# Start-up reordering: input loads moved to one DMA queue, gate preparation deferred, and the value scaling moved earlier in the Vector slot

A Trainium2 kernel in raw Bass, reviewed for correctness before it was run.

## The reference

~~~python
import numpy as np
import jax
import jax.numpy as jnp
def _softmax(x, axis=-1):
    return jax.nn.softmax(x, axis=axis)
def _gelu(x):
    return jax.nn.gelu(x, approximate=True)
def _silu(x):
    return jax.nn.silu(x)
def _sigmoid(x):
    return jax.nn.sigmoid(x)
def _layernorm(x, axis=-1, eps=1e-05):
    m = jnp.mean(x, axis=axis, keepdims=True)
    v = jnp.var(x, axis=axis, keepdims=True)
    return (x - m) / jnp.sqrt(v + eps)
def _scatter_add(tgt, idx, src, axis=0):
    return tgt.at[idx].add(src)
def _segment_sum(src, seg, n):
    return jax.ops.segment_sum(src, seg, n)
kernel_name = 'mk_seq_postln_d1_jaxref_r8_2de4f1'
def setup_inputs(seed: int=0):
    np.random.seed(seed)
    _w = jnp.asarray
    def _L0_attn_setup():
        import jax, jax.numpy as jnp
        import numpy as np
        B, S, D = (8, 512, 128)
        H, DK, DV, L = (8, 64, 64, 32)
        key = jax.random.key(seed)
        ks = jax.random.split(key, 6)
        x = jax.random.normal(ks[0], (B, S, D), dtype=jnp.float32)
        sd = 1.0 / np.sqrt(D)
        Wq = jax.random.normal(ks[1], (D, H * DK), dtype=jnp.float32) * sd
        Wk = jax.random.normal(ks[2], (D, H * DK), dtype=jnp.float32) * sd
        Wv = jax.random.normal(ks[3], (D, H * DV), dtype=jnp.float32) * sd
        betas = jax.random.normal(ks[4], (1, H, 1, DV), dtype=jnp.float32)
        Wo = jax.random.normal(ks[5], (H * DV, D), dtype=jnp.float32) * (1.0 / np.sqrt(H * DV))
        return {'x': x, 'Wq': Wq, 'Wk': Wk, 'Wv': Wv, 'betas': betas, 'Wo': Wo}
    _L0_attn_in = _L0_attn_setup()
    def _L0_ffn_setup():
        import jax, jax.numpy as jnp
        import numpy as np
        B, S, H, F, E = (4, 256, 128, 512, 8)
        key = jax.random.key(seed)
        ks = jax.random.split(key, 8)
        s = 1.0 / np.sqrt(H)
        sf = 1.0 / np.sqrt(F)
        return {'x': jax.random.normal(ks[0], (B, S, H), jnp.float32), 'wr': jax.random.uniform(ks[1], (H, E), jnp.float32, -s, s), 'br': jax.random.uniform(ks[2], (E,), jnp.float32, -s, s), 'w1': jax.random.uniform(ks[3], (E, H, F), jnp.float32, -s, s), 'b1': jax.random.uniform(ks[4], (E, F), jnp.float32, -s, s), 'w2': jax.random.uniform(ks[5], (E, F, H), jnp.float32, -sf, sf), 'b2': jax.random.uniform(ks[6], (E, H), jnp.float32, -sf, sf)}
    _L0_ffn_in = _L0_ffn_setup()
    _d = {'L0_attn_x': _L0_attn_in['x'], 'L0_attn_Wq': _L0_attn_in['Wq'], 'L0_attn_Wk': _L0_attn_in['Wk'], 'L0_attn_Wv': _L0_attn_in['Wv'], 'L0_attn_betas': _L0_attn_in['betas'], 'L0_attn_Wo': _L0_attn_in['Wo'], 'L0_ffn_wr': _L0_ffn_in['wr'], 'L0_ffn_br': _L0_ffn_in['br'], 'L0_ffn_w1': _L0_ffn_in['w1'], 'L0_ffn_b1': _L0_ffn_in['b1'], 'L0_ffn_w2': _L0_ffn_in['w2'], 'L0_ffn_b2': _L0_ffn_in['b2']}
    _x0 = _d['L0_attn_x']
    _d['L0_attn_x'] = jax.random.normal(jax.random.fold_in(jax.random.key(seed), 1), (1, 2048, 128), dtype=_x0.dtype)
    del _x0
    return _d
def reference(L0_attn_x, L0_attn_Wq, L0_attn_Wk, L0_attn_Wv, L0_attn_betas, L0_attn_Wo, L0_ffn_wr, L0_ffn_br, L0_ffn_w1, L0_ffn_b1, L0_ffn_w2, L0_ffn_b2):
    def _L0_attn_ref(x, Wq, Wk, Wv, betas, Wo):
        import jax, jax.numpy as jnp
        import numpy as np
        B, S, D = (8, 512, 128)
        H, DK, DV, L = (8, 64, 64, 32)
        b, s, d = x.shape
        n_seq = s // L
        xs = x.reshape(b, n_seq, L, d)
        def proj(W, dh):
            p = xs @ W
            return p.reshape(b, n_seq, L, H, dh).transpose(1, 0, 3, 2, 4)
        q = proj(Wq, DK)
        k = proj(Wk, DK)
        v = proj(Wv, DV)
        scale = 1.0 / np.sqrt(DK)
        gate = jax.nn.sigmoid(betas)
        mem0 = jnp.zeros((b, H, DK, DV), dtype=x.dtype)
        z0 = jnp.ones((b, H, DK, 1), dtype=x.dtype) / DK
        def step(carry, inp):
            mem, z = carry
            q_s, k_s, v_s = inp
            sq = jax.nn.elu(q_s) + 1.0
            att_mem = sq @ mem / (sq @ z)
            sk = jax.nn.elu(k_s) + 1.0
            mem = mem + jnp.einsum('bhlk,bhlv->bhkv', sk, v_s)
            z = z + sk.sum(axis=-2, keepdims=True).transpose(0, 1, 3, 2)
            att_dot = jax.nn.softmax(jnp.einsum('bhik,bhjk->bhij', q_s, k_s) * scale, axis=-1)
            att = att_dot @ v_s
            att = gate * att_mem + (1.0 - gate) * att
            return ((mem, z), att)
        _, outs = jax.lax.scan(step, (mem0, z0), (q, k, v))
        out = outs.transpose(1, 0, 3, 2, 4).reshape(b, s, H * DV)
        return out @ Wo
    def _L0_ffn_ref(x, wr, br, w1, b1, w2, b2):
        import jax, jax.numpy as jnp
        import numpy as np
        B, S, H, F, E = (4, 256, 128, 512, 8)
        scores = jnp.einsum('bsh,he->bse', x, wr) + br
        expert_id = jnp.argmax(scores, axis=-1)
        h = jnp.einsum('bsh,ehf->ebsf', x, w1) + b1[:, None, None, :]
        h = jax.nn.gelu(h, approximate=False)
        y = jnp.einsum('ebsf,efh->ebsh', h, w2) + b2[:, None, None, :]
        one_hot = jax.nn.one_hot(expert_id, E, dtype=x.dtype)
        out = jnp.einsum('ebsh,bse->bsh', y, one_hot)
        return out
    x = L0_attn_x
    x = _layernorm(x + _L0_attn_ref(x, L0_attn_Wq, L0_attn_Wk, L0_attn_Wv, L0_attn_betas, L0_attn_Wo), axis=-1)
    x = _layernorm(x + _L0_ffn_ref(x, L0_ffn_wr, L0_ffn_br, L0_ffn_w1, L0_ffn_b1, L0_ffn_w2, L0_ffn_b2), axis=-1)
    return x
_drawn_inputs = setup_inputs
def setup_inputs(seed=0):
    import zlib
    import numpy as np
    out = dict(_drawn_inputs(seed))
    spreads = {}
    factors = {'L0_ffn_b1': 3.144}
    for name, (base, spread) in spreads.items():
        noise = np.random.default_rng([zlib.crc32(name.encode()), seed]).standard_normal(out[name].shape)
        drawn = base * np.exp(spread * noise) if base else spread * noise
        out[name] = jnp.asarray(drawn.astype(out[name].dtype))
    for name, factor in factors.items():
        out[name] = (out[name] * factor).astype(out[name].dtype)
    return out
~~~

## The kernel before

This version passed the check below.

Parts that the change does not touch are left out, as marked.

~~~python
from contextlib import ExitStack
import concourse.bass as bass
from concourse import mybir
ALU = mybir.AluOpType
ACT = mybir.ActivationFunctionType
AX_X = mybir.AxisListType.X
F32 = mybir.dt.float32
I32 = mybir.dt.int32
BF16 = mybir.dt.bfloat16
P = 128
EPS = 1e-5
def build_program(nc, x, wq, wk, wv, betas, wo, wr, br, w1, b1, w2, b2, out):
    _, S, D = x.shape
    H, DV = betas.shape[1], betas.shape[3]
    DK = wq.shape[1] // H
    L = 32
    E, _, F = w1.shape
    NT = S // P
    NP = H // 2
    HD = H * DV
    FC = F // P
    PL = P - L
    V1 = DV + 1
    NS = (S + E * (P - 1)) // P
    ROW = D + 1
    REGION = S
    DUMMY = E * REGION
    SCALE = 1.0 / float(DK) ** 0.5
    W1P = F + FC
    W2P = FC * D
    WARM = 6
    assert D == P and 2 * DK == P and DK == DV and P == 4 * L and HD == 512 and F == 512 and NT % 2 == 0
    assert S < 4096 and NS % 2 == 1
    routed = nc.dram_tensor("routed_rows", [DUMMY + P, ROW], F32).ap()
    with ExitStack() as ctx:
        def sb(name, shape, dt=F32):
            return ctx.enter_context(nc.sbuf_tensor(name, shape, dt))
        def sem(name):
            return ctx.enter_context(nc.semaphore(name))
# ... lines 40 to 110 left out
        bank = [ctx.enter_context(nc.psum_tensor(f"bank{i}", [P, 512], F32)) for i in range(8)]
        RB = 4 * P - E
        QB, KB, XB, AB, OB, TB = bank[0], bank[1], bank[2], bank[3:5], bank[5:7], bank[7]
# ... lines 114 to 135 left out
        def counted(eng, t, lo, hi):
            if isinstance(t, int):
                return lambda d: t + d + 1
            held = {d: eng.snap(t + (d + 1)) for d in range(lo, hi + 1)}
            return lambda d: held[d]
        def wait(eng, semaphore, value):
            if isinstance(value, int) and value <= 0:
                return
            eng.wait_ge(semaphore, value)
        def token_slots(eng, slot):
            for t in range(-1, 4):
                slot(t, t % 2, None)
            with eng.Fori(2, (NT - 2) // 2) as i:
                for u in range(2):
                    slot(eng.snap(i * 2 + u), u, i)
            for t in range(NT - 2, NT + 2):
                slot(t, t % 2, None)
        def tile_in(t, d):
            return not isinstance(t, int) or 0 <= t + d < NT
        def stored_value(t, u, i):
            if i is None:
                return 16 * ((t - 3) // 2 + 1)
            return i * 16 + (16 * u - 16)
# ... lines 159 to 162 left out
        def set_block(copy, b, u):
            q = (b + 3) % 4 * L
            return copy(pT[L * b:L * b + L, u, :, q:q + L], pblk[q:q + L, u, :, :])
        block = ctx.enter_context(nc.Block())
        @block.sync
        def _(sp):
            xv = x.rearrange("a (t p) d -> p (a t) d", p=P)
            xd = x_sb[:, :].rearrange("p (t d) -> p t d", d=D)
            def load_x(lo, hi, semaphore):
                sp.dma_start(xd[0:PL, lo:hi], xv[L:P, lo:hi]).then_inc(semaphore, 16)
                sp.dma_start(xd[PL:P, lo:hi], xv[0:L, lo:hi]).then_inc(semaphore, 16)
            load_x(0, 1, l_x0)
            sp.dma_start(wk_sb[:, :], wk).then_inc(l_wk, 16)
            sp.wait_ge(l_wq, 16)
            sp.wait_ge(l_wv, 16)
            load_x(1, NT, l_x)
            sp.dma_start(wo_sb[:, :, :], wo.rearrange("(c p) n -> p c n", p=P)).then_inc(l_late, 16)
            sp.dma_start(wr_sb[:, :], wr).then_inc(l_late, 16)
            sp.dma_start(br_bc[:, :], br.rearrange("(a e) -> a e", a=1).to_broadcast([P, E])).then_inc(l_late, 16)
            sp.dma_start(b1_rows[:, :], b1.rearrange("e (c p) -> (e c) p", p=P)).then_inc(l_late, 16)
            sp.dma_start(b2_sb[:, :], b2.rearrange("(a e) d -> a (e d)", a=1).to_broadcast([P, E * D])) \
                .then_inc(l_moe, 16)
            sp.dma_start(w1_v[:, :, 0:F], w1.rearrange("e h f -> h e f")).then_inc(l_moe, 16)
            for e in range(E):
                sp.dma_start(w2_v[:, e, 0:FC * D].rearrange("p (c n) -> p c n", c=FC),
                             w2[e].rearrange("(c p) n -> p c n", p=P)).then_inc(l_moe, 16)
            sp.wait_ge(filler, 2)
            for e in range(E):
                sp.dma_start(routed[e * REGION:(e + 1) * REGION, :].rearrange("(p j) c -> p (j c)", p=P).bitcast(I32),
                             fill[:, :, :].rearrange("p j c -> p (j c)")).then_inc(filled, 16)
            sp.dma_start(routed[DUMMY:DUMMY + P, :].bitcast(I32), fill[:, 0, :]).then_inc(filled, 16)
            sp.wait_ge(sched, 9)
            for k in range(NS):
                row = sp.value_load(row_i[0:1, k:k + 1], min_val=0, max_val=DUMMY)
                if k == 0:
                    sp.wait_ge(stored[0], 16 * (NT // 2))
                    sp.wait_ge(stored[1], 16 * (NT // 2))
                wait(sp, got[k % 4], turns(k - 4))
                sp.dma_start(xg[:, k * ROW:(k + 1) * ROW], routed[bass.ds(row, P), :]).then_inc(got[k % 4], 16)
        @block.gpsimd
        def _(pool):
# ... lines 204 to 222 left out
            def slot(t, u, i):
# ... lines 224 to 230 left out
                if tile_in(t, -1):
                    wait(pool, stored[w], stored_value(t, u, i))
                    nc.gpsimd.tensor_copy(x1[:, w, D:ROW].bitcast(I32), ids_i[:, bass.ds(t - 1, 1)])
                    pool.wait_ge(s["mv_ready"], n(-1))
                    nc.gpsimd.tensor_tensor(var[:, w, :], mv[:, w, 1:2], eps[:, :], ALU.add).then_inc(s["var_ready"], 1)
                    pool.wait_ge(s["var_ready"], n(-1))
                    nc.gpsimd.tensor_tensor(rstd[:, w, :], var[:, w, :], mhalf[:, :], ALU.pow) \
                        .then_inc(s["rstd_ready"], 1)
                if tile_in(t, -2):
                    pool.wait_ge(filled, 16 * (E + 1))
                    pool.wait_ge(s["slot_ready"], n(-2))
                    nc.gpsimd.indirect_dma_start(
                        out=routed, out_offset=bass.IndirectOffsetOnAxis(ap=place_i[:, u:u + 1], axis=0),
                        in_=x1[:, u, :], in_offset=None, bounds_check=DUMMY - 1, oob_is_err=False) \
                        .then_inc(stored[u], 16)
                    if not (isinstance(t, int) and t == NT + 1):
                        wait(pool, s["cum_ready"], n(-3))
                        wait(pool, s["rank_done"], n(-2))
                        nc.gpsimd.tensor_tensor(cum[:, :], cum[:, :], oh[:, u, :], ALU.add).then_inc(s["cum_ready"], 1)
                if tile_in(t, 1):
                    pool.wait_ge(s["v_ready"], n(1))
                    nc.gpsimd.tensor_tensor(vg[:, w, :, 0:DV], v[:, w, :].rearrange("p (h d) -> p h d", h=H),
                                            gate[:, :].rearrange("p (h d) -> p h d", h=H), ALU.mult) \
                        .then_inc(s["vg_ready"], 1)
            pool.wait_ge(c_id, 8)
            pool.wait_ge(c_dve1, 12)
            pool.wait_ge(g_dve, 3)
            token_slots(pool, slot)
            for k in range(NS + 1):
                u = k % 2
                if in_moe(k):
                    pool.wait_ge(m["ymv_ready"], k + 1)
                    nc.gpsimd.tensor_tensor(var[:, u, :], mv[:, u, 1:2], eps[:, :], ALU.add).then_inc(m["yvar_ready"], 1)
                    pool.wait_ge(m["yvar_ready"], k + 1)
                    nc.gpsimd.tensor_tensor(rstd[:, u, :], var[:, u, :], mhalf[:, :], ALU.pow) \
                        .then_inc(m["yrstd_ready"], 1)
                if in_moe(k - 1):
                    pool.wait_ge(m["ob_ready"], k)
                    nc.gpsimd.indirect_dma_start(
                        out=out.rearrange("a s d -> (a s) d"),
                        out_offset=bass.IndirectOffsetOnAxis(ap=xg[:, k * ROW - 1:k * ROW].bitcast(I32), axis=0),
                        in_=ob[:, (k - 1) % 4, :], in_offset=None, bounds_check=S - 1, oob_is_err=False) \
                        .then_inc(sent[(k - 1) % 4], 16)
            for j in range(4):
                pool.wait_ge(sent[j], turns(NS - 1 - (NS - 1 - j) % 4))
        @block.scalar
        def _(act):
            act.dma_start(wq_sb[:, :], wq).then_inc(l_wq, 16)
            act.dma_start(gate[:, :], betas.rearrange("a h b d -> (a b) (h d)").to_broadcast([P, HD])) \
                .then_inc(l_beta, 16)
            act.dma_start(wv_sb[:, :], wv).then_inc(l_wv, 16)
            act.wait_ge(c_pool, 1)
            nc.scalar.activation(q_exp[:, 0:1], ones[:, 0:1], ACT.Exp).then_inc(g_exp, 1)
            def slot(t, u, i):
                n = counted(act, t, -1, 1)
                w = 1 - u
                if tile_in(t, 0):
                    for g in range(2):
                        act.wait_ge(s[f"s{g}_done"], n(0))
                        sv = (QB, XB)[g][:, :].rearrange("p (h j) -> p h j", h=4)
                        for b in range(4):
                            r = slice(L * b, L * b + L)
                            c = (b + 1) % 4 * L
                            last = nc.scalar.activation(sl[r, u, g:H:2, :], sv[r, :, c:c + L], ACT.Copy)
                    last.then_inc(s["sl_ready"], 1)
                if tile_in(t, -1):
                    act.wait_ge(s["attT_done"], n(-1))
                    nc.scalar.activation(attT[:, w, :, :].rearrange("p c n -> p (c n)"), TB[:, :], ACT.Copy) \
                        .then_inc(s["attT_ready"], 1)
                if tile_in(t, 0):
                    act.wait_ge(s["sub_ready"], n(0))
                    nc.scalar.activation(pe_[:, u, :, :], sl[:, u, :, :], ACT.Exp, scale=SCALE) \
                        .then_inc(s["exp_ready"], 1)
                    act.wait_ge(s["skt_done"], n(0))
                    nc.scalar.activation(sk[:, u, :], KB[:, :], ACT.Copy).then_inc(s["sk_tok_ready"], 1)
                def take_v():
                    act.wait_ge(s["v_done"], n(1))
                    nc.scalar.activation(v[:, w, :], XB[:, :], ACT.Copy).then_inc(s["v_ready"], 1)
                if tile_in(t, 1):
                    if not tile_in(t, 0):
                        act.wait_ge(l_beta, 16)
                        nc.scalar.activation(gate[:, :], gate[:, :], ACT.Exp, scale=-1.0).then_inc(g_exp, 1)
                    act.wait_ge(s["xT_done"], n(1))
                    nc.scalar.activation(xT[:, w, L:L + P], XB[:, 0:P], ACT.Copy)
                    nc.scalar.activation(xT[:, w, 0:L], XB[:, PL:P], ACT.Copy).then_inc(s["xT_ready"], 1)
                    if tile_in(t, 0):
                        take_v()
                    act.wait_ge(s["q_done"], n(1))
                    nc.scalar.activation(qT[:, w, :, :].rearrange("p c n -> p (c n)"), QB[:, :], ACT.Copy)
                if tile_in(t, 0):
                    act.wait_ge(s["pblk_ready"], n(0))
                    for b in (2, 3):
                        last = set_block(lambda o, a: nc.scalar.activation(o, a, ACT.Copy), b, u)
                    last.then_inc(s["pT2_ready"], 1)
                if tile_in(t, 1):
                    nc.scalar.activation(q_exp[:, :], QB[:, :], ACT.Exp)
                    nc.scalar.activation(q_relu[:, :], QB[:, :], ACT.Relu).then_inc(s["q_ready"], 1)
                    act.wait_ge(s["k_done"], n(1))
                    nc.scalar.activation(kT[:, w, :, :].rearrange("p c n -> p (c n)"), KB[:, :], ACT.Copy) \
                        .then_inc(s["kt_ready"], 1)
                    if not tile_in(t, 0):
                        take_v()
                    nc.scalar.activation(k_exp[:, :], KB[:, :], ACT.Exp)
                    nc.scalar.activation(k_relu[:, :], KB[:, :], ACT.Relu).then_inc(s["k_ready"], 1)
                if tile_in(t, -1):
                    act.wait_ge(s["x1T_done"], n(-1))
                    nc.scalar.activation(x1T[:, w, :], TB[:, 0:P], ACT.Copy).then_inc(s["x1T_ready"], 1)
            token_slots(act, slot)
            nc.scalar.activation(q_exp[:, 0:1], ones[:, 0:1], ACT.Gelu)
            act.wait_ge(sched, 9)
            act.wait_ge(l_moe, 16 * (E + 2))
            act.wait_ge(b1_ready, 1)
            e = act.value_load(exp_i[0:1, 0:1], min_val=0, max_val=E - 1)
            for k in range(-2, NS):
                u, w = k % 2, 1 - k % 2
                if in_moe(k + 1):
                    act.wait_ge(m["xgt_done"], k + 2)
                    nc.scalar.activation(xgT[:, w, :], (XB, TB)[w][:, 0:P], ACT.Copy).then_inc(m["xgT_ready"], 1)
                if in_moe(k):
                    act.wait_ge(m["h_done"], k + 1)
                    wait(act, m["y_done"], k - 1)
                    for c in range(FC):
                        last = nc.scalar.activation(hT[:, u, c, :], bank[u][:, c * P:(c + 1) * P], ACT.Gelu,
                                                    bias=w1s[:, k % 3, F + c:F + c + 1])
                    last.then_inc(m["gelu_ready"], 1)
                if in_moe(k + 2):
                    wait(act, m["gelu_ready"], k)
                    nc.scalar.activation(w1s[:, (k + 2) % 3, :], w1_sb[:, bass.ds(e * W1P, W1P)], ACT.Copy) \
                        .then_inc(m["w1s_ready"], 1)
                if in_moe(k + 3):
                    e = act.value_load(exp_i[0:1, k + 3:k + 4], min_val=0, max_val=E - 1)
        @block.tensor
        def _(pe):
            def half(h):
                return slice(DK * (h % 2), DK * (h % 2) + DK)
            pe.wait_ge(c_id, 1)
            def keep_busy(bank_, times):
                for _ in range(times):
                    nc.tensor.matmul(bank_[:, 0:P], ident[:, :], ident[:, :], start=True, stop=True)
            keep_busy(TB, WARM)
            def slot(t, u, i):
                n = counted(pe, t, -3, 1)
                w = 1 - u
                filling = isinstance(t, int) and (t == 0 or t >= NT)
                def fill_in(*times):
                    if filling:
# ... lines 377 to 385 left out
                if tile_in(t, 0):
                    pe.wait_ge(s["kt_ready"], n(0))
                    pe.wait_ge(s["v_ready"], n(0))
                    for h in range(H):
                        p, g = h // 2, h % 2
# ... lines 391 to 394 left out
                if tile_in(t, -2):
                    pe.wait_ge(s["x1T_ready"], n(-2))
                    pe.wait_ge(s["mem_ready"], NT - 1 if isinstance(t, int) and t >= NT else n(-1))
                    nc.tensor.matmul(AB[1][:, RB:RB + E], x1T[:, u, :], wr_sb[:, :], start=True, stop=True) \
                        .then_inc(s["rt_done"], 1)
                fill_in(4, 4, 6)
                if tile_in(t, -1):
                    pe.wait_ge(s["att_ready"], n(-1))
                    for p in range(NP):
                        last = nc.tensor.transpose(TB[:, p * P:(p + 1) * P], att[:, w, p * P:(p + 1) * P], ident[:, :])
                    last.then_inc(s["attT_done"], 1)
                if tile_in(t, 0):
# ... lines 407 to 419 left out
                if tile_in(t, -1):
                    if isinstance(t, int) and t == 1:
                        pe.wait_ge(l_late, 64)
                    pe.wait_ge(s["attT_ready"], n(-1))
                    for p in range(NP):
                        last = nc.tensor.matmul(TB[:, 0:D], attT[:, w, p, :], wo_sb[:, p, :],
                                                start=(p == 0), stop=(p == NP - 1))
                    last.then_inc(s["wo_done"], 1)
                if tile_in(t, -2):
                    pe.wait_ge(s["oh_ready"], n(-2))
                    pe.wait_ge(s["a_ready"], NT if isinstance(t, int) and t >= NT else n(0))
                    wait(pe, s["cum_ready"], n(-3))
                    nc.tensor.matmul(AB[0][:, 0:E], before_h[:, :], oh[:, u, :], start=True, stop=False)
                    nc.tensor.matmul(AB[0][:, 0:E], ones_h[:, :], cum[:, :], start=False, stop=True) \
                        .then_inc(s["rank_done"], 1)
                    if isinstance(t, int) and t == NT + 1:
                        nc.tensor.matmul(TB[0:1, 0:E], ones_h[:, 0:1], oh[:, u, :], start=True, stop=False)
                        nc.tensor.matmul(TB[0:1, 0:E], ones_h[:, 0:1], cum[:, :], start=False, stop=True) \
                            .then_inc(n_done, 1)
                def next_x():
                    if tile_in(t, 0):
                        pe.wait_ge(s["xin_ready"], n(0))
                        pe.wait_ge(s["sl_ready"], n(0))
                        rows = xin[:, w, :]
                    else:
                        pe.wait_ge(l_x0, 32)
                        rows = x_sb[:, 0:D]
                    nc.tensor.transpose(XB[:, 0:P], rows, ident[:, :]).then_inc(s["xT_done"], 1)
                def next_v():
                    nc.tensor.matmul(XB[:, :], xT[:, w, 0:P], wv_sb[:, :], start=True, stop=True).then_inc(s["v_done"], 1)
                if tile_in(t, 0):
                    pe.wait_ge(s["a_ready"], n(0))
                    pe.wait_ge(s["vg_ready"], n(0))
                    wait(pe, s["mem_ready"], n(-1))
                    for g in range(2):
                        for q in range(2):
                            p = 2 * g + q
                            nc.tensor.matmul(OB[g][:, q * 2 * V1:(q + 1) * 2 * V1], sqT[:, u, p, :], mem[:, u, p, :],
                                             start=(q == 0), stop=False, skip_group_check=True)
                        for h in range(4 * g, 4 * g + 4):
                            last = nc.tensor.matmul(OB[g][0:PL, (h % 4) * V1:(h % 4 + 1) * V1], aT[:, u, h, :],
                                                    vg[0:PL, u, h, :], start=False, stop=True, skip_group_check=True)
                        if g == 0 and tile_in(t, 1):
                            next_x()
                    last.then_inc(s["o_done"], 1)
                elif tile_in(t, 1):
                    next_x()
                if tile_in(t, 1):
                    pe.wait_ge(s["xT_ready"], n(1))
                    if tile_in(t, 0):
                        next_v()
                    for c, dst, wt, o in (("q", QB, wq_sb, L), ("k", KB, wk_sb, 0)):
                        if not tile_in(t, 0):
                            pe.wait_ge((l_wq, l_wk)[c == "k"], 16)
                        elif c == "k":
                            pe.wait_ge(s["sk_tok_ready"], n(0))
# ... lines 476 to 478 left out
                        last.then_inc(s[f"{c}_done"], 1)
                    if not tile_in(t, 0):
                        pe.wait_ge(l_wv, 16)
                        next_v()
                if isinstance(t, int) and t == NT:
                    nc.tensor.transpose(KB[:, 0:E * FC], b1_rows[:, :], ident[0:E * FC, 0:E * FC]).then_inc(b1_T, 1)
                fill_in(0, 11, 28)
                if tile_in(t, -1):
                    pe.wait_ge(s["x1_ready"], n(-1))
                    nc.tensor.transpose(TB[:, 0:P], x1[:, w, 0:D], ident[:, :]).then_inc(s["x1T_done"], 1)
                fill_in(0, 3, 0)
                if tile_in(t, 0) and tile_in(t, 1):
                    pe.wait_ge(s["sk_tok_ready"], n(0))
                    wait(pe, s["place_ready"], n(-2))
# ... lines 493 to 500 left out
            for k in range(-2, NS):
                u, w = k % 2, 1 - k % 2
                if in_moe(k + 2):
                    pe.wait_ge(got[(k + 2) % 4], turns(k + 2))
                    wait(pe, m["xgT_ready"], k + 1)
                    nc.tensor.transpose((XB, TB)[u][:, 0:P], xg[:, (k + 2) * ROW:(k + 2) * ROW + D], ident[:, :]) \
                        .then_inc(m["xgt_done"], 1)
                if in_moe(k + 1):
# ... lines 509 to 523 left out
        def _(dve):
            V = nc.vector
            V.memset(mhalf[:, :], -0.5).then_inc(c_dve1, 1)
            V.memset(eps[:, :], EPS).then_inc(c_dve1, 1)
            V.memset(ones_h[:, :], 1.0).then_inc(c_dve1, 1)
            V.memset(pT[:, :, :, :], 0.0).then_inc(c_dve1, 1)
            V.memset(mem[:, :, :, :], 0.0).then_inc(c_dve1, 1)
            V.memset(cum[:, :], 0.0).then_inc(c_dve1, 1)
            V.memset(vg[:, :, :, DV:V1], 1.0).then_inc(c_dve1, 1)
            for b in range(3):
                V.memset(mask[L * b:L * b + L, L * b:PL], 1.0).then_inc(c_dve1, 1)
                if b > 0:
                    V.memset(mask[L * b:L * b + L, 0:L * b], 0.0).then_inc(c_dve1, 1)
            dve.wait_ge(c_dve1, 12)
            V.memset(mem[0:DK, 0, :, DV:V1], 1.0 / DK).then_inc(c_dve, 1)
            V.memset(mem[DK:P, 0, :, V1 + DV:2 * V1], 1.0 / DK).then_inc(c_dve, 1)
            dve.wait_ge(g_exp, 2)
            V.tensor_scalar(ungate[:, :], gate[:, :], 1.0, None, ALU.add).then_inc(g_dve, 1)
            dve.wait_ge(g_dve, 1)
            V.reciprocal(gate[:, 0:HD // 2], ungate[:, 0:HD // 2]).then_inc(g_dve, 1)
            def other_half():
                V.reciprocal(gate[:, HD // 2:HD], ungate[:, HD // 2:HD]).then_inc(g_dve, 1)
            def constants():
                dve.wait_ge(g_dve, 3)
                V.tensor_scalar(ungate[:, :], gate[:, :], -1.0, 1.0, ALU.mult, ALU.add).then_inc(g_dve, 1)
                dve.wait_ge(c_id, 8)
                V.tensor_copy(before_h[:, :], before[:, :])
                V.tensor_scalar(e_f[:, :], e_i[:, :], float(-E), None, ALU.add)
                V.tensor_copy(steps[:, :], seq_i[:, 0:NT])
                V.tensor_copy(tile_n[:, :], seq_i[:, NT:NT + NS])
                V.tensor_scalar(base_f[:, :], e_i[:, :], float(REGION), None, ALU.mult).then_inc(c_dve, 1)
                dve.wait_ge(c_dve, 3)
                dve.wait_ge(g_dve, 4)
                dve.wait_ge(l_x0, 32)
                dve.wait_ge(l_x, 32)
            def bc(ap, *shape):
                return ap.unsqueeze(2).to_broadcast(list(shape))
            def keep_earlier(g, u):
                return V.tensor_tensor(aT[:, u, g:H:2, :], AB[g][0:PL, 0:4 * PL].rearrange("p (h i) -> p h i", h=4),
                                       mask[:, :].unsqueeze(1).to_broadcast([PL, 4, PL]), ALU.mult)
            def slot(t, u, i):
                n = counted(dve, t, -2, 1)
                w = 1 - u
                def link(ins, name, d):
                    ins.then_inc(s[name], 1)
                    dve.wait_ge(s[name], n(d))
                cur, prv, pp = tile_in(t, 0), tile_in(t, -1), tile_in(t, -2)
                if pp:
                    if isinstance(t, int) and t == 2:
                        dve.wait_ge(l_late, 64)
                    dve.wait_ge(s["rt_done"], n(-2))
                    link(V.tensor_tensor(score[:, :], AB[1][:, RB:RB + E], br_bc[:, :], ALU.add), "score_ready", -2)
                    link(V.tensor_reduce(top[:, :], score[:, :], AX_X, ALU.max), "top_ready", -2)
                    link(V.scalar_tensor_tensor(out=cand[:, :], in0=score[:, :], scalar=top[:, 0:1], in1=e_f[:, :],
                                                op0=ALU.is_equal, op1=ALU.mult), "cand_ready", -2)
                    link(V.tensor_reduce(first[:, :], cand[:, :], AX_X, ALU.min), "first_ready", -2)
                    V.tensor_scalar(oh[:, u, :], e_f[:, :], first[:, 0:1], None, ALU.is_equal).then_inc(s["oh_ready"], 1)
                if cur:
                    dve.wait_ge(s["sl_ready"], n(0))
                    V.tensor_reduce(smax[:, :], sl[:, u, :, :], AX_X, ALU.max).then_inc(s["max_ready"], 1)
                    dve.wait_ge(s["a0_done"], n(0))
                    keep_earlier(0, u)
                    dve.wait_ge(s["a1_done"], n(0))
                    keep_earlier(1, u).then_inc(s["a_ready"], 1)
                    dve.wait_ge(s["max_ready"], n(0))
                    V.tensor_tensor(sl[:, u, :, :], sl[:, u, :, :], bc(smax[:, :], P, H, L), ALU.subtract) \
                        .then_inc(s["sub_ready"], 1)
                if prv:
                    dve.wait_ge(s["wo_done"], n(-1))
                    V.tensor_tensor(resid[:, w, :], TB[:, 0:D], x_sb[:, bass.ds((t - 1) * D, D)], ALU.add) \
                        .then_inc(s["resid_ready"], 1)
                if cur:
                    dve.wait_ge(s["exp_ready"], n(0))
                    V.tensor_reduce(rowsum[:, :], pe_[:, u, :, :], AX_X, ALU.add).then_inc(s["sum_ready"], 1)
                if cur:
                    dve.wait_ge(s["sum_ready"], n(0))
                    V.reciprocal(rrow[:, :], rowsum[:, :]).then_inc(s["rrow_ready"], 1)
                if prv:
                    dve.wait_ge(s["resid_ready"], n(-1))
                    V.bn_stats(stats[:, :], resid[:, w, :]).then_inc(s["stats_ready"], 1)
                if pp:
                    dve.wait_ge(s["rank_done"], n(-2))
                    if prv:
                        dve.wait_ge(s["stats_ready"], n(-1))
                    V.tensor_tensor(place[:, :], AB[0][:, 0:E], base_f[:, :], ALU.add).then_inc(s["place_ready"], 1)
                elif prv:
                    dve.wait_ge(s["stats_ready"], n(-1))
                if prv:
                    V.bn_aggr(mv[:, w, :], stats[:, :]).then_inc(s["mv_ready"], 1)
                if pp:
                    dve.wait_ge(s["place_ready"], n(-2))
                    link(V.tensor_tensor(place_oh[:, :], place[:, :], oh[:, u, :], ALU.mult), "place_oh_ready", -2)
                    link(V.tensor_reduce(place_f[:, :], place_oh[:, :], AX_X, ALU.add), "place_f_ready", -2)
                    V.tensor_copy(place_i[:, u:u + 1], place_f[:, :]).then_inc(s["slot_ready"], 1)
                if cur:
                    dve.wait_ge(s["v_ready"], n(0))
                    V.tensor_tensor(vu[:, u, :, :].rearrange("p h d -> p (h d)"), v[:, u, :], ungate[:, :], ALU.mult) \
                        .then_inc(s["vu_ready"], 1)
                if prv:
                    dve.wait_ge(s["rstd_ready"], n(-1))
                    wait(dve, stored[w], stored_value(t, u, i))
                    V.tensor_scalar(x1[:, w, 0:D], resid[:, w, :], mv[:, w, 0:1], rstd[:, w, 0:1],
                                    ALU.subtract, ALU.mult).then_inc(s["x1_ready"], 1)
                if cur:
                    dve.wait_ge(s["o_done"], n(0))
                    for g in range(2):
                        o = OB[g][:, 0:4 * V1].rearrange("p (h d) -> p h d", h=4)[:, :, DV]
                        last = V.tensor_copy(den[:, 4 * g:4 * g + 4], o)
                    link(last, "den_ready", 0)
                    dve.wait_ge(s["rrow_ready"], n(0))
                    V.tensor_tensor(pscale[:, :], den[:, :], rrow[:, :], ALU.mult).then_inc(s["pscale_ready"], 1)
                    V.reciprocal(rden[:, u, :], den[:, :])
                    dve.wait_ge(s["pscale_ready"], n(0))
                    link(V.tensor_tensor(pn[:, u, :, :], pe_[:, u, :, :], bc(pscale[:, :], P, H, L), ALU.mult),
                         "pn_ready", 0)
                    link(V.transpose(pblk[:, u, :, :], pn[:, u, :, :]), "pblk_ready", 0)
                    set_block(V.tensor_copy, 0, u)
                    set_block(V.tensor_copy, 1, u).then_inc(s["pT_ready"], 1)
                def sigma(c, dst, ex, re):
                    dve.wait_ge(s[f"{c}_ready"], n(1))
                    return V.scalar_tensor_tensor(out=dst[:, w, :, :].rearrange("p c n -> p (c n)"), in0=ex[:, :],
                                                  scalar=1.0, in1=re[:, :], op0=ALU.min, op1=ALU.add)
                if cur and tile_in(t, 1):
                    dve.wait_ge(s["u_done"], n(0))
                    for g in range(2):
                        for b in range(2):
                            r, c = slice(DK * b, DK * b + DK), slice(V1 * b, V1 * b + V1)
                            upd = AB[g][:, 0:4 * V1].rearrange("p (q n) -> p q n", q=2)
                            last = V.tensor_tensor(mem[r, w, 2 * g:2 * g + 2, c], upd[r, :, c],
                                                   mem[r, u, 2 * g:2 * g + 2, c], ALU.add)
                    last.then_inc(s["mem_ready"], 1)
                if tile_in(t, 1):
                    sigma("q", sqT, q_exp, q_relu)
                if isinstance(t, int) and t < 0:
                    other_half()
                if cur:
                    dve.wait_ge(s["pv_done"], n(0))
                    for g in range(2):
                        o = OB[g][:, 0:4 * V1].rearrange("p (h d) -> p h d", h=4)[:, :, 0:DV]
                        last = V.tensor_tensor(att[:, u, g * 256:(g + 1) * 256].rearrange("p (h d) -> p h d", h=4), o,
                                               bc(rden[:, u, 4 * g:4 * g + 4], P, 4, DV), ALU.mult)
                    last.then_inc(s["att_ready"], 1)
                if tile_in(t, 1):
                    sigma("k", skT, k_exp, k_relu).then_inc(s["sk_ready"], 1)
                if isinstance(t, int) and t < 0:
                    constants()
            token_slots(dve, slot)
            did = [0]
# ... lines 672 to 675 left out
            def row3(ap, shape, axis):
                return ap.unsqueeze(axis).to_broadcast([1, *shape])
            dve.wait_ge(l_moe, 16 * (E + 2))
            dve.wait_ge(b1_T, 1)
            V.tensor_copy(w1_v[:, :, F:W1P], KB[:, 0:E * FC].rearrange("p (e c) -> p e c", c=FC)).then_inc(b1_ready, 1)
            dve.wait_ge(n_done, 1)
            step(V.tensor_tensor(cmp1[:, :, :], row3(TB[0:1, 0:E], (E, NT), 2), row3(steps[:, :], (E, NT), 1), ALU.is_gt))
            step(V.tensor_reduce(tiles[:, :], cmp1[:, :, :], AX_X, ALU.add))
            V.tensor_scalar(skip[:, :], tiles[:, :], -float(P), float(REGION), ALU.mult, ALU.add)
            step(V.tensor_tensor(cmp2[:, :, :], row3(tiles[:, :], (E, E), 1), upto[:, :, :], ALU.mult))
            step(V.tensor_reduce(ends[:, :], cmp2[:, :, :], AX_X, ALU.add))
            step(V.tensor_tensor(cmp3[:, :, :], row3(tile_n[:, :], (NS, E), 2), row3(ends[:, :], (NS, E), 1), ALU.is_ge))
            V.tensor_reduce(passed[:, :], cmp3[:, :, :], AX_X, ALU.add)
            step(V.tensor_tensor(cmp4[:, :, :], cmp3[:, :, :], row3(skip[:, :], (NS, E), 1), ALU.mult))
            V.tensor_scalar(exp_i[:, :], passed[:, :], float(E - 1), None, ALU.min)
            step(V.tensor_reduce(skipped[:, :], cmp4[:, :, :], AX_X, ALU.add))
            step(V.scalar_tensor_tensor(out=row_f[:, :], in0=tile_n[:, :], scalar=float(P), in1=skipped[:, :],
                                        op0=ALU.mult, op1=ALU.add))
            step(V.tensor_scalar(row_i[:, :], row_f[:, :], float(DUMMY), None, ALU.min))
            e = dve.value_load(exp_i[0:1, 0:1], min_val=0, max_val=E - 1)
            for k in range(-1, NS + 1):
                u, w = k % 2, 1 - k % 2
                if in_moe(k + 1):
# ... lines 699 to 701 left out
                    V.tensor_tensor(xb[:, w, :], xg[:, (k + 1) * ROW:(k + 1) * ROW + D], b2_sb[:, bass.ds(e * D, D)],
                                    ALU.add).then_inc(m["xb_ready"], 1)
                if in_moe(k + 2):
                    e = dve.value_load(exp_i[0:1, k + 2:k + 3], min_val=0, max_val=E - 1)
                if in_moe(k):
                    dve.wait_ge(m["y_done"], k + 1)
                    dve.wait_ge(m["xb_ready"], k + 1)
                    V.tensor_tensor(yr[:, u, :], OB[u][:, 0:D], xb[:, u, :], ALU.add).then_inc(m["yr_ready"], 1)
                if in_moe(k - 1):
                    dve.wait_ge(m["yrstd_ready"], k)
                    wait(dve, sent[(k - 1) % 4], turns(k - 5))
                    V.tensor_scalar(ob[:, (k - 1) % 4, :], yr[:, w, :], mv[:, w, 0:1], rstd[:, w, 0:1],
                                    ALU.subtract, ALU.mult).then_inc(m["ob_ready"], 1)
                if in_moe(k):
                    dve.wait_ge(m["yr_ready"], k + 1)
# ... lines 717 to 719 left out
_INS = ['L0_attn_x', 'L0_attn_Wq', 'L0_attn_Wk', 'L0_attn_Wv', 'L0_attn_betas', 'L0_attn_Wo', 'L0_ffn_wr', 'L0_ffn_br',
        'L0_ffn_w1', 'L0_ffn_b1', 'L0_ffn_w2', 'L0_ffn_b2']
def kernel(**inputs):
# ... lines 723 to 728 left out
    for name in _INS:
        a = _np.ascontiguousarray(inputs[name])
        arrays[f"in_{name}"] = a
        args.append(nc.dram_tensor(f"in_{name}", a.shape, _mybir.dt.from_np(a.dtype), kind="ExternalInput").ap())
    shape = inputs['L0_attn_x'].shape
    args.append(nc.dram_tensor("out_0", shape, _mybir.dt.float32, kind="ExternalOutput").ap())
# ... lines 735 to 738 left out
~~~

## The change

The change shortens the path to the first token tile. All start-up loads are issued from the sync queue in order of need, so the scalar engine spends no time issuing DMAs. The sigmoid-gate work on ScalarE no longer stands in front of the first `xT` and `qT` copies, and two dummy matmuls keep the tensor engine active while it waits for `xT_ready`. In each slot the Vector engine computes `vu` right after the row maximum, where it would otherwise wait for the `a0` matmuls.

~~~diff
--- before.py
+++ after.py
@@ -171,11 +171,13 @@
             def load_x(lo, hi, semaphore):
                 sp.dma_start(xd[0:PL, lo:hi], xv[L:P, lo:hi]).then_inc(semaphore, 16)
                 sp.dma_start(xd[PL:P, lo:hi], xv[0:L, lo:hi]).then_inc(semaphore, 16)
             load_x(0, 1, l_x0)
+            sp.dma_start(wq_sb[:, :], wq).then_inc(l_wq, 16)
             sp.dma_start(wk_sb[:, :], wk).then_inc(l_wk, 16)
-            sp.wait_ge(l_wq, 16)
-            sp.wait_ge(l_wv, 16)
+            sp.dma_start(gate[:, :], betas.rearrange("a h b d -> (a b) (h d)").to_broadcast([P, HD])) \
+                .then_inc(l_beta, 16)
+            sp.dma_start(wv_sb[:, :], wv).then_inc(l_wv, 16)
             load_x(1, NT, l_x)
             sp.dma_start(wo_sb[:, :, :], wo.rearrange("(c p) n -> p c n", p=P)).then_inc(l_late, 16)
             sp.dma_start(wr_sb[:, :], wr).then_inc(l_late, 16)
             sp.dma_start(br_bc[:, :], br.rearrange("(a e) -> a e", a=1).to_broadcast([P, E])).then_inc(l_late, 16)
@@ -274,12 +276,8 @@
             for j in range(4):
                 pool.wait_ge(sent[j], turns(NS - 1 - (NS - 1 - j) % 4))
         @block.scalar
         def _(act):
-            act.dma_start(wq_sb[:, :], wq).then_inc(l_wq, 16)
-            act.dma_start(gate[:, :], betas.rearrange("a h b d -> (a b) (h d)").to_broadcast([P, HD])) \
-                .then_inc(l_beta, 16)
-            act.dma_start(wv_sb[:, :], wv).then_inc(l_wv, 16)
             act.wait_ge(c_pool, 1)
             nc.scalar.activation(q_exp[:, 0:1], ones[:, 0:1], ACT.Exp).then_inc(g_exp, 1)
             def slot(t, u, i):
                 n = counted(act, t, -1, 1)
@@ -306,11 +304,8 @@
                 def take_v():
                     act.wait_ge(s["v_done"], n(1))
                     nc.scalar.activation(v[:, w, :], XB[:, :], ACT.Copy).then_inc(s["v_ready"], 1)
                 if tile_in(t, 1):
-                    if not tile_in(t, 0):
-                        act.wait_ge(l_beta, 16)
-                        nc.scalar.activation(gate[:, :], gate[:, :], ACT.Exp, scale=-1.0).then_inc(g_exp, 1)
                     act.wait_ge(s["xT_done"], n(1))
                     nc.scalar.activation(xT[:, w, L:L + P], XB[:, 0:P], ACT.Copy)
                     nc.scalar.activation(xT[:, w, 0:L], XB[:, PL:P], ACT.Copy).then_inc(s["xT_ready"], 1)
                     if tile_in(t, 0):
@@ -322,8 +317,11 @@
                     for b in (2, 3):
                         last = set_block(lambda o, a: nc.scalar.activation(o, a, ACT.Copy), b, u)
                     last.then_inc(s["pT2_ready"], 1)
                 if tile_in(t, 1):
+                    if not tile_in(t, 0):
+                        act.wait_ge(l_beta, 16)
+                        nc.scalar.activation(gate[:, :], gate[:, :], ACT.Exp, scale=-1.0).then_inc(g_exp, 1)
                     nc.scalar.activation(q_exp[:, :], QB[:, :], ACT.Exp)
                     nc.scalar.activation(q_relu[:, :], QB[:, :], ACT.Relu).then_inc(s["q_ready"], 1)
                     act.wait_ge(s["k_done"], n(1))
                     nc.scalar.activation(kT[:, w, :, :].rearrange("p c n -> p (c n)"), KB[:, :], ACT.Copy) \
@@ -444,8 +442,10 @@
                     else:
                         pe.wait_ge(l_x0, 32)
                         rows = x_sb[:, 0:D]
                     nc.tensor.transpose(XB[:, 0:P], rows, ident[:, :]).then_inc(s["xT_done"], 1)
+                    if not tile_in(t, 0):
+                        keep_busy(TB, 2)
                 def next_v():
                     nc.tensor.matmul(XB[:, :], xT[:, w, 0:P], wv_sb[:, :], start=True, stop=True).then_inc(s["v_done"], 1)
                 if tile_in(t, 0):
                     pe.wait_ge(s["a_ready"], n(0))
@@ -536,15 +536,15 @@
                     V.memset(mask[L * b:L * b + L, 0:L * b], 0.0).then_inc(c_dve1, 1)
             dve.wait_ge(c_dve1, 12)
             V.memset(mem[0:DK, 0, :, DV:V1], 1.0 / DK).then_inc(c_dve, 1)
             V.memset(mem[DK:P, 0, :, V1 + DV:2 * V1], 1.0 / DK).then_inc(c_dve, 1)
-            dve.wait_ge(g_exp, 2)
-            V.tensor_scalar(ungate[:, :], gate[:, :], 1.0, None, ALU.add).then_inc(g_dve, 1)
-            dve.wait_ge(g_dve, 1)
-            V.reciprocal(gate[:, 0:HD // 2], ungate[:, 0:HD // 2]).then_inc(g_dve, 1)
-            def other_half():
+            def gates():
+                dve.wait_ge(g_exp, 2)
+                V.tensor_scalar(ungate[:, :], gate[:, :], 1.0, None, ALU.add).then_inc(g_dve, 1)
+                dve.wait_ge(g_dve, 1)
+                V.reciprocal(gate[:, 0:HD // 2], ungate[:, 0:HD // 2]).then_inc(g_dve, 1)
+            def constants():
                 V.reciprocal(gate[:, HD // 2:HD], ungate[:, HD // 2:HD]).then_inc(g_dve, 1)
-            def constants():
                 dve.wait_ge(g_dve, 3)
                 V.tensor_scalar(ungate[:, :], gate[:, :], -1.0, 1.0, ALU.mult, ALU.add).then_inc(g_dve, 1)
                 dve.wait_ge(c_id, 8)
                 V.tensor_copy(before_h[:, :], before[:, :])
@@ -580,8 +580,11 @@
                     V.tensor_scalar(oh[:, u, :], e_f[:, :], first[:, 0:1], None, ALU.is_equal).then_inc(s["oh_ready"], 1)
                 if cur:
                     dve.wait_ge(s["sl_ready"], n(0))
                     V.tensor_reduce(smax[:, :], sl[:, u, :, :], AX_X, ALU.max).then_inc(s["max_ready"], 1)
+                    dve.wait_ge(s["v_ready"], n(0))
+                    V.tensor_tensor(vu[:, u, :, :].rearrange("p h d -> p (h d)"), v[:, u, :], ungate[:, :], ALU.mult) \
+                        .then_inc(s["vu_ready"], 1)
                     dve.wait_ge(s["a0_done"], n(0))
                     keep_earlier(0, u)
                     dve.wait_ge(s["a1_done"], n(0))
                     keep_earlier(1, u).then_inc(s["a_ready"], 1)
@@ -614,12 +617,8 @@
                     dve.wait_ge(s["place_ready"], n(-2))
                     link(V.tensor_tensor(place_oh[:, :], place[:, :], oh[:, u, :], ALU.mult), "place_oh_ready", -2)
                     link(V.tensor_reduce(place_f[:, :], place_oh[:, :], AX_X, ALU.add), "place_f_ready", -2)
                     V.tensor_copy(place_i[:, u:u + 1], place_f[:, :]).then_inc(s["slot_ready"], 1)
-                if cur:
-                    dve.wait_ge(s["v_ready"], n(0))
-                    V.tensor_tensor(vu[:, u, :, :].rearrange("p h d -> p (h d)"), v[:, u, :], ungate[:, :], ALU.mult) \
-                        .then_inc(s["vu_ready"], 1)
                 if prv:
                     dve.wait_ge(s["rstd_ready"], n(-1))
                     wait(dve, stored[w], stored_value(t, u, i))
                     V.tensor_scalar(x1[:, w, 0:D], resid[:, w, :], mv[:, w, 0:1], rstd[:, w, 0:1],
@@ -651,12 +650,12 @@
                             upd = AB[g][:, 0:4 * V1].rearrange("p (q n) -> p q n", q=2)
                             last = V.tensor_tensor(mem[r, w, 2 * g:2 * g + 2, c], upd[r, :, c],
                                                    mem[r, u, 2 * g:2 * g + 2, c], ALU.add)
                     last.then_inc(s["mem_ready"], 1)
+                if isinstance(t, int) and t < 0:
+                    gates()
                 if tile_in(t, 1):
                     sigma("q", sqT, q_exp, q_relu)
-                if isinstance(t, int) and t < 0:
-                    other_half()
                 if cur:
                     dve.wait_ge(s["pv_done"], n(0))
                     for g in range(2):
                         o = OB[g][:, 0:4 * V1].rearrange("p (h d) -> p h d", h=4)[:, :, 0:DV]
~~~

## The check

The check is the build for the chip, then a run in the instruction-level simulator with its race detector on. The run must end, and the outputs must be finite and agree with the reference within bounds. The ways it can end:

A. it passes
B. a data race: two accesses to the same memory (SBUF, PSUM or DRAM) that nothing orders, a PSUM bank conflict among them
C. a semaphore race: a wait that different increments can meet, or an increment or clear that is not ordered with a wait and can change what the wait sees
D. deadlock or hang: instructions wait on each other for ever, whether the build finds the cycle, the simulator stops, or the run times out
E. NaN or inf turns up in an output or on the way
F. wrong values: finite, but they differ from the reference by more than the check allows
G. a read of memory that was never written or still holds another tile's data, or an access out of bounds
H. the build refuses the kernel: no space, an operand or instruction that the hardware rules do not allow, or a check of the builder such as low-precision accumulation
I. the chip stops the program with an error

## The review, before the run

**Loads.**
- `wq_sb`, `gate` and `wv_sb` each still get one DMA of +16 on their own semaphore.
- The consumers wait directly: PE has `pe.wait_ge((l_wq, l_wk)[c == "k"], 16)` and `pe.wait_ge(l_wv, 16)`, and ACT has `act.wait_ge(l_beta, 16)`.
- The two removed `sp.wait_ge` lines only delayed `load_x(1, NT, l_x)` and what follows it on `sp`. They protected no buffer.
- `sp` has no wait before these DMAs, so nothing can block them. The broadcast form used for `gate` is already used on this queue for `br` and `b2`.

**`g_exp`.** It still gets two increments from ACT in program order: the preamble Exp, then the gate Exp. The second now follows `q_done(0)`. That needs `xT_ready`, `l_wq` and PE, none of which waits on DVE or Pool beyond `c_pool` and `c_id`. DVE's `wait_ge(g_exp, 2)` therefore closes no cycle.

**`gate` / `ungate` on DVE.**
- For t = -1 the `pp`, `prv` and `cur` branches are all empty, so `gates()` runs exactly where the preamble code ran.
- The increments are `ungate` (1), first reciprocal (2), second reciprocal (3), `1 - gate` (4).
- The second reciprocal reads `ungate` after `wait_ge(g_dve, 1)`. The overwrite of `ungate` comes after `wait_ge(g_dve, 3)`, so both its read-after-write and write-after-read are covered.
- Pool's `wait_ge(g_dve, 3)` still covers both halves of `gate`.
- The third increment now follows `sigma("k")`, which needs `k_ready(0)`. ACT reaches that after `k_done` and `v_done`, from PE alone. Pool's `vg` is first needed in PE slot 0, so there is no deadlock.

**ACT move.** The gate Exp sits between the `qT` copy and `q_exp`. It touches only SBUF `gate`, and QB stays valid because PE overwrites it only in slot 0, after the later `kt_ready`. The guard `not tile_in(t, 0)` inside `tile_in(t, 1)` holds only for t = -1.

**`keep_busy(TB, 2)`.** It also runs only at t = -1; a symbolic t makes `tile_in(t, 0)` true. It writes TB (bank 7), while ACT reads XB (bank 2). The first TB readers are in slot 1, behind `attT_done`, and the earlier WARM matmuls used the same bank and operands. `ident` is covered by `pe.wait_ge(c_id, 1)`.

**`vu` move (least trusted, since it runs every trip).**
- Wait: DVE needs `v_ready` = t+1, which ACT gives in slot t-1. DVE has just passed `sl_ready(t)`, issued in ACT slot t, so the wait is already met. For t = 0, ACT gives `v_ready` in slot -1, also before `sl_ready(0)`.
- Overwriting `vu[:, u]`: its PE readers are the `pv` matmuls of tile t-2, and DVE passed `pv_done(t-2)` at the end of its slot t-2.
- Overwriting `v`: ACT writes the half of tile t-1 during slot t, after `v_done(t+1)`. PE issues that matmul after waiting `a_ready(t)`, which follows `vu(t-1)` on DVE. Moving `vu` earlier only widens the margin.
- `ungate` is final at t = 0, because `constants()` waits `g_dve` 4.
- Signal meaning: `vu_ready` now comes before the `resid` and `place` work. A consumer using it as a proxy for those would break. The visible hazards have their own signals: `place_ready` for AB[0], `x1_ready` for TB. The `pv` matmul must also wait for the `pT` blocks, which DVE and ACT write after `den`, so OB is safe. Its exact waits lie in omitted lines, which is the remaining doubt.
- The count is unchanged: one `v_ready` wait and one `vu_ready` increment per tile.

**Rest.** Every name resolves: `other_half` is gone together with its call, and `gates` is defined before `slot`. Shapes, dtypes and arithmetic are the same. No new memory is allocated or read before it is written.

A 92%, B 3%, C 1%, D 2%, E 0.3%, F 0.7%, G 0.4%, H 0.5%, I 0.1%

Forecast: A.

## The result

The version passed the check.

## Which parts matter

Each of these was run through the same check:

- the change without its part at lines 175 to 177 (from `sp.dma_start(wk_sb[:, :], wk).then_inc(l_wk, 16)`) of the kernel before: deadlocked ("DeadlockException: Deadlock detected! / simulate(): machine quiescent with 63 timeline(s) still parked — deadlock: /   core 0 I-1698: parked on DeviceAcquire { device: Engine { engine: PE, component: WAIT_STAGE }, role: OTHER, parts: DeviceParts { mask: 65535, mode: 0 } }")
- the change without its part at lines 278 to 312 (from `act.dma_start(wq_sb[:, :], wq).then_inc(l_wq, 16)`) of the kernel before: failed with a data race ("RaceCondition: Single-core race (core 0) / WRITE(wq_sb) without proper synchronization with prior op WRITE(wq_sb) that updates l_wq to 16, but this WRITE only waited on l_wq >= 0. Both are SDMA packets (numbered per (queue, engine) ring, over the whole run, in the order their producers registered them): prior is packets on HWDGE queue of Activation (qActDynamicHW) engines 0,1,2,3,4,5,6,7,8,9,10,11,12,13,14,15 (#0 on engine 0); current is packets on HWDGE queue of SP (qSPDynamicHW) engines 0,1,2,3,4,5,6,7,8,9,10,11,12,13,14,15 (#2 on engine 0): different ")

## Why

The version passed. Two runs with a part left out bear on the load move. The rest depends on reading, plus the pass itself.

**Loads: one issuer, one increment per semaphore.** `wq_sb`, `gate` and `wv_sb` each have one DMA, now on `sp`, with +16 on `l_wq`, `l_beta` and `l_wv`. PE waits for the weights and ACT for `gate` (`act.wait_ge(l_beta, 16)`), so the issuing engine does not matter to the consumers.
- Without the sync-queue part, the check deadlocked. ACT's DMAs were gone and nothing replaced them, while `sp.wait_ge(l_wq, 16)` and `sp.wait_ge(l_wv, 16)` were back after the `wk_sb` load. No holder sits later in the code: at least one increment is missing altogether. PE needs `l_wq` and `l_wv` in slot -1, and ACT needs `l_beta` there. The tool names a parked PE instruction but no semaphore, so this chain is read from the code.
- Without the scalar-queue part, both engines loaded `wq_sb`, and the race detector reported two unordered writes to it. By its line span that part also removes the old gate Exp. The run would then have kept two such Exps, but the race stopped it first.

**Gate Exp on ACT.** It now follows the `qT` copy, still after `wait_ge(l_beta, 16)` and only at t = -1. The preamble Exp and this one bring `g_exp` to 2. To reach it ACT needs `xT_done` and `q_done`, which in slot -1 PE gives from loads, `ident` and `xT_ready`. Nothing there waits for the gate work on DVE, so `wait_ge(g_exp, 2)` in `gates()` closes no cycle.

**`ungate` and `gate` on DVE.** The increments of `g_dve` count 1 (`ungate`), 2 (first half), 3 (second half), 4 (`1 - gate`). `gates()` waits for 1 before either reciprocal reads `ungate`. `constants()` issues the second reciprocal before `dve.wait_ge(g_dve, 3)`, and only then overwrites `ungate`. With that wait one line earlier, DVE would wait at 2 for its own next increment (not run). Pool's `pool.wait_ge(g_dve, 3)` still covers both halves. The third increment now comes after `sigma("k")`, whose `k_ready` ACT can give in slot -1 without Pool's token slots, which stand behind that wait.

**Dummy matmuls on TB.** The guard `if not tile_in(t, 0)` inside `next_x` leaves only t = -1, since `tile_in(t, 0)` is true for every later call, a symbolic t included. At that point TB holds only warm-up results, and its first reader waits for `attT_done`. Without the guard, each call from t = 1 on would overwrite TB after `wo_done`, while DVE may still read it into `resid`, with no wait between in the printed lines (not run).

**`vu` moved up.** PE passes `pe.wait_ge(s["v_ready"], n(0))` before the slot's score matmuls, so by the time DVE passes `sl_ready`, `v_ready` is already met. For t = 0, ACT gives it in slot -1. `vu` now precedes `a_ready(t)`, so PE's `a_ready` wait before the next `v` matmul orders the reuse of `v` more strongly than before. The count stays one `vu_ready` per tile. `constants()` finishes `ungate` before slot 0.

**Not settled.** The printed lines show no wait on `vu_ready`; the exact waits of the `pv` matmul lie in lines left out. No run shown isolates the `vu` move, the dummy matmuls or the `gates()` split, and none measures whether the start-up became faster.

## On a chip

The pass says nothing about speed. The Trainium skill, page "DMA: Bandwidth & Descriptors", states that DMAs issued from different engines share the same 16 DMA engines, so moving loads off ACT's queue gains no DMA engine; it takes their issue time off ACT and puts it on SP. The same page says a queue does not order its DMAs' completion; in the code the consumers of the moved loads wait on full counts (16 each), so the single queue is not relied on for order.

## The review in hindsight

The forecast was right. For the load move the deciding step was "each still get one DMA of +16 on their own semaphore": the two partial runs broke exactly that, one way by losing increments (deadlock), the other by loading `wq_sb` twice (data race). The count of `g_dve` from 1 to 4 and the t = -1 guard on `keep_busy(TB, 2)` answered two of the other new orderings.

One small gap: for reuse of `v`, the review named only `vu` as a reader. Pool's `vg` product reads `v` too. It is safe, because PE waits `vg_ready` for the current tile before the next `v` matmul, and the change does not touch that order, but the review did not close it. It rightly marked the exact waits of the `pv` matmul as resting on lines left out.

## What to carry to other kernels

When a load moves from one engine's queue to another, check both ends together. Removing the old issue without adding the new one leaves waits that nothing satisfies, and keeping both gives two writes to one buffer, unordered unless a wait stands between them; both faults happened in the partial runs. Check also that the consumers wait on the load's own semaphore for the full count, since, as the DMA page says, the queue does not order completion.
